# A change to a kernel

A Trainium2 kernel in Tile. Each change is traced through the code before it is run; then its result is given, and at the end why.

## The inputs

From the reference program:

~~~python
kernel_name = 'mk_gnn_preln_d1_gnn_r8_49c34e'
_drawn_inputs = setup_inputs
def setup_inputs(seed: int=0):
    np.random.seed(seed)
    _w = jnp.asarray
    def _rec_inputs():
        import jax
        import jax.numpy as jnp
        _gk = jax.random.key(seed)
        x = -0.000202 + 1 * jax.random.normal(jax.random.fold_in(_gk, 1), (12500, 128), jnp.float32)
        _s = jax.random.randint(jax.random.fold_in(_gk, 2), (200000,), 0, 12500, jnp.int32)
        _d = jax.random.randint(jax.random.fold_in(_gk, 3), (200000,), 0, 12500, jnp.int32)
        _loop = jnp.arange(12500, dtype=jnp.int32)
        src = jnp.concatenate([_s, _d, _loop])
        dst = jnp.concatenate([_d, _s, _loop])
        _o = jnp.argsort(dst, stable=True)
        src = src[_o]
        dst = dst[_o]
        edge_attr_64 = 0.000155561 + 1.00019 * jax.random.normal(jax.random.fold_in(_gk, 11), (412500, 64), jnp.float32)
        return (x, src, dst, edge_attr_64)
    x, src, dst, edge_attr_64 = _rec_inputs()
    def _L0_gnn_setup():
        import jax, jax.numpy as jnp
        import numpy as np
        N_NODES, N_EDGES = (6250, 75000)
        NODE_DIM, EDGE_DIM = (128, 64)
        H, HD = (4, 32)
        key = jax.random.key(seed)
        k = jax.random.split(key, 6)
        node_features = jax.random.normal(k[0], (N_NODES, NODE_DIM), jnp.float32)
        edge_indices = jax.random.randint(k[1], (2, N_EDGES), 0, N_NODES, jnp.int32)
        edge_features = jax.random.normal(k[2], (N_EDGES, EDGE_DIM), jnp.float32)
        W_node = jax.random.normal(k[3], (H * HD, NODE_DIM), jnp.float32) / np.sqrt(NODE_DIM).astype(np.float32)
        W_edge = jax.random.normal(k[4], (H * HD, EDGE_DIM), jnp.float32) / np.sqrt(EDGE_DIM).astype(np.float32)
        a = jax.random.normal(k[5], (H, 3 * HD), jnp.float32)
        return {'node_features': node_features, 'edge_indices': edge_indices, 'edge_features': edge_features, 'W_node': W_node, 'W_edge': W_edge, 'a': a}
    _L0_gnn_all = _L0_gnn_setup()
    _L0_gnn_in = {k: v for k, v in _L0_gnn_all.items() if k in ('W_node', 'W_edge', 'a')}
    del _L0_gnn_all
    return {'x': x, 'src': src, 'dst': dst, 'edge_attr_64': edge_attr_64, 'L0_gnn_W_node': _L0_gnn_in['W_node'], 'L0_gnn_W_edge': _L0_gnn_in['W_edge'], 'L0_gnn_a': _L0_gnn_in['a']}
def setup_inputs(seed=0):
    import zlib
    import numpy as np
    out = dict(_drawn_inputs(seed))
    spreads = {}
    factors = {}
    for name, (base, spread) in spreads.items():
        noise = np.random.default_rng([zlib.crc32(name.encode()), seed]).standard_normal(out[name].shape)
        drawn = base * np.exp(spread * noise) if base else spread * noise
        out[name] = jnp.asarray(drawn.astype(out[name].dtype))
    for name, factor in factors.items():
        out[name] = (out[name] * factor).astype(out[name].dtype)
    return out
~~~

## The kernel

This version passes the check below. Parts that the changes do not touch are left out, as marked.

~~~python
from contextlib import ExitStack
import concourse.bass as bass
import concourse.tile as tile
from concourse import mybir
from concourse.bass import ds
from concourse.masks import make_identity
from concourse._compat import with_exitstack
F32 = mybir.dt.float32
BF16 = mybir.dt.bfloat16
I32 = mybir.dt.int32
AF = mybir.ActivationFunctionType
OP = mybir.AluOpType
AX = mybir.AxisListType
ENG = mybir.EngineType
P = 128
N = 12500
D = 128
E = 412500
K = 64
H = 4
HD = D // H
T = 7
CE = T * P
CT = 2 * T
NCH = -(-E // CE)
LAST = -(-(E - (NCH - 1) * CE) // P)
SB = 4
CB = 2 * SB
NBT = -(-NCH // CB)
NSC = NBT * SB
NC2 = NSC * 2
COLS = NSC * CT
HALF = 4 * P
MB = 2
MC = MB * CB
W = 32
G = 3
NB = -(-N // P)
NQ = NB * (P // W)
GB = 7
XB = 9
XS = 3
R = CB * H
NQT = P // R
AW = HD + 3
HB = HD + 1
EROW = H * AW
ROW = EROW + H
BUF = max(CE, MC * 2 * AW, CB * H * AW)
BANKS = 2
BIG = 2.0**100
EPS = 1e-5
def tiles_of(sc):
    return [T if c < NCH - 1 else LAST for c in (2 * sc, 2 * sc + 1) if c < NCH]
def merges():
    pairs = [(b, b + MB - 1) for b in range(0, NBT - MB, MB)]
    return pairs + [(b, b) for b in range(len(pairs) * MB, NBT)]
def merge_of(b):
    return next((i, j) for i, j in merges() if i <= b <= j)
def chunks_of(first, last):
    return min((last + 1) * CB, NCH) - first * CB
def parts():
    got, b0 = [], 0
    for n in [GB] * 13 + [5, NB - 13 * GB - 5]:
        last = (b0 + n) * P + 2 * W
        b = next((b for _, b in merges() if (b + 1) * CB * CE * N >= last * E), NBT - 1)
        got.append((b0, n, b if b0 + n < NB else NBT - 1))
        b0 += n
    return got
def groups_of(n):
    if n <= 4:
        return [(0, n, 0)]
    return [(0, 4, 0), (n - 4, 4, n - 4)]
# ... lines 74 to 86 left out
):
    nc = tc.nc
    NG = -(-NC2 // P)
    const = ctx.enter_context(tc.tile_pool(name="const", bufs=1))
    dram = ctx.enter_context(tc.tile_pool(name="dram", bufs=1, space=bass.MemoryType.DRAM))
    table = dram.tile([NB * P, ROW], F32, name="table")
    pens = dram.tile([NC2, CE + 1], F32, name="pens")
    ident = const.tile([P, P], F32, name="ident")
    make_identity(nc, ident)
    rsame = const.tile([P, W], F32, name="rsame")
    tsel = const.tile([P, P // W], F32, name="tsel")
    riota = const.tile([P, W], F32, name="riota")
    nc.gpsimd.iota(riota, pattern=[[1, W]], base=0, channel_multiplier=0,
                   allow_small_or_imprecise_dtypes=True)
    eps = const.tile([P, 1], F32, name="eps")
    nc.gpsimd.memset(eps, EPS)
    rcol = const.tile([P, 1], F32, name="rcol")
    floor = const.tile([P, NC2], F32, name="floor")
    acc = const.tile([P, NQ, AW], F32, name="acc")
    lastm = const.tile([P, NC2, 2], F32, name="lastm")
    new = const.tile([P, NC2], F32, name="new")
    nid = const.tile([P, NC2 // 4], F32, name="nid")
    q0 = const.tile([1, NC2], I32, name="q0")
    least_i = const.tile([1, NC2], I32, name="least_i")
    wa3 = const.tile([P, SB, R], F32, name="wa3")
    ext = const.tile([P, NG, 2], F32, name="ext")
    base = const.tile([1, NC2], F32, name="base")
    bad = const.tile([1, NC2], F32, name="bad")
    left_row = const.tile([1, NSC], F32, name="left_row")
    down = const.tile([1, NSC], F32, name="down")
    nc.gpsimd.iota(down, pattern=[[-1, NSC]], base=NSC, channel_multiplier=0,
                   allow_small_or_imprecise_dtypes=True)
    total = const.tile([1, 1], I32, name="total")
    twb = const.tile([P, 2, 2, R], F32, name="twb")
    nc.gpsimd.memset(twb, 0.0)
    gate = const.tile([P, 1], F32, name="gate")
    sums = const.tile([W, 1], F32, name="sums")
    carry_m = const.tile([P, 1], F32, name="carry_m")
    nc.gpsimd.memset(carry_m, 0.0)
    carry = const.tile([P, AW - 1], F32, name="carry")
    nc.gpsimd.memset(carry, 0.0)
    indices = ctx.enter_context(tc.tile_pool(name="indices", bufs=3))
    def index(b):
        got = []
        for what, name in ((src, "src"), (dst, "dst")):
            t = indices.tile([P, SB * CT], I32, name=name)
            nc.sync.dma_start(t, what[:, b * SB * CT:(b + 1) * SB * CT])
            got.append(t)
        return got
    with (
        tc.manual_schedule(),
        tc.tile_pool(name="prep1", bufs=1) as p1,
        tc.tile_pool(name="prep2", bufs=2) as p2,
        tc.tile_pool(name="prep_ps", bufs=2, space=bass.MemoryType.PSUM) as pps,
    ):
        wn = p1.tile([P, D], F32, name="wn")
        nc.scalar.dma_start(wn, w_node)
        we = p1.tile([P, 2, K], F32, name="we")
        for s in range(2):
            nc.scalar.dma_start(we[:, s, :], w_edge)
        ac = p1.tile([P, 3], F32, name="ac")
        nc.scalar.dma_start(ac, a_col)
        first = p1.tile([P, 1], F32, name="first")
        nc.scalar.activation(first, eps, AF.Sqrt)
        pid = p1.tile([P, 1], I32, name="pid")
        nc.gpsimd.iota(pid, pattern=[[0, 1]], base=0, channel_multiplier=1)
        pr = p1.tile([P, 2], I32, name="pr")
        nc.vector.tensor_scalar(pr[:, 0:1], pid, W - 1, None, op0=OP.bitwise_and)
        nc.vector.tensor_scalar(pr[:, 1:2], pid, 5, None, op0=OP.arith_shift_right)
        prf = p1.tile([P, 2], F32, name="prf")
# ... lines 157 to 162 left out
        wall = p1.tile([P, ROW], F32, name="wall")
        nc.gpsimd.memset(wall, 0.0)
        rises, pens_sb = [], []
        def load_extents():
            for g in range(NG):
                n = min(P, NC2 - g * P)
                dch = p1.tile([P, CE], I32, name=f"dch{g}")
                nc.sync.dma_start(dch[:n, :], dstc[g * P:g * P + n, :])
                rise = p1.tile([P, CE - 1], I32, name=f"rise{g}")
                pen = p1.tile([P, CE + 1], F32, name=f"pen{g}")
                nc.gpsimd.memset(pen, -BIG)
                rises.append((dch, rise))
                pens_sb.append(pen)
        def extent(g):
            n = min(P, NC2 - g * P)
            (dch, rise), pen = rises[g], pens_sb[g]
            nc.vector.tensor_tensor(rise[:n, :], dch[:n, 1:], dch[:n, :CE - 1], op=OP.subtract)
            nc.vector.tensor_scalar(pen[:n, 1:CE], rise[:n, :], 0.0, -BIG, op0=OP.not_equal, op1=OP.mult)
            nc.sync.dma_start(pens[g * P:g * P + n, :], pen[:n, :])
            nc.vector.tensor_reduce(ext[:n, g, 0:1], dch[:n, :], AX.X, OP.min)
            nc.vector.tensor_reduce(ext[:n, g, 1:2], rise[:n, :], AX.X, OP.min)
        class Rows:
            pass
        sizes = [XS, 2 * XS] + [XB] * ((NB - 3 * XS) // XB)
        sizes += [2 * XS, NB - sum(sizes) - 2 * XS]
        def load_rows(b0, n):
            full = min(n, (N - b0 * P) // P)
            s = Rows()
            s.b0, s.n = b0, n
            s.x = p2.tile([P, XB, D], F32, name="xg", bufs=5)
            nc.sync.dma_start(s.x[:, :full, :],
                              x[b0 * P:(b0 + full) * P, :].rearrange("(b p) d -> p b d", p=P))
            if full < n:
                nc.gpsimd.memset(s.x[:, full, :], 0.0)
                rest = N - (b0 + full) * P
                nc.sync.dma_start(s.x[:rest, full, :], x[(b0 + full) * P:N, :])
            s.stats = p2.tile([P, XB, 2, 3], F32, name="stats", bufs=5)
            s.units = []
            for i0 in range(0, n, XS):
                u = Rows()
                u.s, u.i0, u.m = s, i0, min(XS, n - i0)
                s.units.append(u)
            return s
        def measure(u):
            s = u.s
            for i in range(u.i0, u.i0 + u.m):
                nc.vector.bn_stats(s.stats[:, i, :, :].rearrange("p a b -> p (a b)"), s.x[:, i, :])
            if u is not s.units[-1]:
                return
            n = s.n
            tot = p2.tile([P, XB, 2], F32, name="tot", bufs=5)
            nc.vector.tensor_tensor(tot[:, :n, :], s.stats[:, :n, 0, 1:], s.stats[:, :n, 1, 1:], op=OP.add)
            dif = p2.tile([P, XB], F32, name="dif", bufs=5)
            nc.vector.tensor_tensor(dif[:, :n], s.stats[:, :n, 0, 1], s.stats[:, :n, 1, 1], op=OP.subtract)
            nc.vector.scalar_tensor_tensor(dif[:, :n], dif[:, :n], D / 4.0, dif[:, :n], op0=OP.mult, op1=OP.mult)
            nc.vector.tensor_tensor(dif[:, :n], dif[:, :n], tot[:, :n, 1], op=OP.add)
            s.mean2, s.var = tot[:, :n, 0], dif[:, :n]
            measured.append(s)
        def root(s):
            n = s.n
            s.rstd = p2.tile([P, XB], F32, name="rstd", bufs=5)
            nc.scalar.activation(s.rstd[:, :n], s.var, AF.Sqrt, bias=eps, scale=1.0 / D)
            rooted.append(s)
        def deviate(s):
            n = s.n
            nc.vector.reciprocal(s.rstd[:, :n], s.rstd[:, :n])
            s.shift = p2.tile([P, XB], F32, name="shift", bufs=5)
            nc.vector.scalar_tensor_tensor(s.shift[:, :n], s.mean2, -0.5, s.rstd[:, :n], op0=OP.mult, op1=OP.mult)
        def normalize(u):
            s = u.s
            u.hn = p2.tile([P, XS, D], F32, name="hn", bufs=3)
            for i in range(u.m):
                k = slice(u.i0 + i, u.i0 + i + 1)
                if i == XS - 1 and u.i0 < 2 * XS:
                    nc.vector.tensor_scalar(u.hn[:, i, :], s.x[:, k, :].rearrange("p b d -> p (b d)"),
                                            s.rstd[:, k], s.shift[:, k], op0=OP.mult, op1=OP.add)
                else:
                    nc.scalar.activation(u.hn[:, i, :], s.x[:, k, :].rearrange("p b d -> p (b d)"), AF.Identity,
                                         scale=s.rstd[:, k], bias=s.shift[:, k])
        def turn(u):
            pt = pps.tile([P, XS, P], F32, name="pt")
            for i in range(u.m):
                nc.tensor.transpose(pt[:, i, :], u.hn[:, i, :], ident)
            u.pt = pt
        def keep_turned(u):
            u.hT = p2.tile([P, XS, P], F32, name="hT", bufs=3)
            nc.vector.tensor_scalar(u.hT[:, :u.m, :], u.pt[:, :u.m, :], 0.0, None, op0=OP.max)
        def project(u):
            u.ph = pps.tile([P, XS, ROW], F32, name="ph")
            for i in range(u.m):
                nc.tensor.matmul(u.ph[:, i, :], u.hT[:, i, :], wall, start=True, stop=True)
        def keep_rows(u):
            s = u.s
            if u is s.units[0]:
                s.rows = p2.tile([P, XB, ROW], F32, name="rows")
            rows = s.rows[:, u.i0:u.i0 + u.m, :]
            nc.scalar.copy(rows, u.ph[:, :u.m, :])
            nc.gpsimd.memset(rows[:, :, :EROW].rearrange("p b (h k) -> p b h k", h=H)[:, :, :, HD:HD + 2], 1.0)
            return s if u is s.units[-1] else None
        def write(s):
            nc.scalar.dma_start(table[s.b0 * P:(s.b0 + s.n) * P, :].rearrange("(b p) c -> p b c", p=P),
                                s.rows[:, :s.n, :])
        starts = [sum(sizes[:i]) for i in range(len(sizes))]
        groups, units, measured, rooted = [], [], [], []
        def load_next():
            if len(groups) < len(sizes):
                s = load_rows(starts[len(groups)], sizes[len(groups)])
                groups.append(s)
                units.extend(s.units)
        for _ in range(5):
            load_next()
        ahead = 8
        for u in units[:ahead - 2]:
            measure(u)
            for s in rooted:
                deviate(s)
            rooted.clear()
            for s in measured:
                root(s)
            measured.clear()
        a_diag = p1.tile([P, 3, H], F32, name="a_diag")
        nc.vector.tensor_tensor(a_diag, ac[:, :, None].to_broadcast([P, 3, H]),
                                tsel[:, None, :].to_broadcast([P, 3, H]), op=OP.mult)
        pw = pps.tile([P, D], F32, name="pw", bufs=1)
        nc.tensor.transpose(pw, wn, ident)
        wall_h = wall[:, :EROW].rearrange("p (h k) -> p h k", h=H)
        nc.vector.tensor_copy(wall_h[:, :, :HD], pw.rearrange("p (h d) -> p h d", h=H))
        pa = pps.tile([P, 2 * H], F32, name="pw", bufs=1)
        nc.tensor.matmul(pa, wn, a_diag[:, 0:2, :].rearrange("p j h -> p (j h)"), start=True, stop=True)
        nc.vector.tensor_copy(wall_h[:, :, AW - 1], pa[:, :H])
        nc.vector.tensor_copy(wall[:, EROW:], pa[:, H:])
        full = None
        k = -2
        while k < len(units):
            for s in rooted:
                deviate(s)
            rooted.clear()
            if 0 <= k:
                project(units[k])
            if k + 2 < len(units):
                normalize(units[k + 2])
            for s in measured:
                root(s)
            measured.clear()
            if full:
                write(full)
            if k + 2 < len(units):
                turn(units[k + 2])
                u = units[k + 2]
                if u is u.s.units[-1]:
                    load_next()
            full = keep_rows(units[k]) if 0 <= k else None
            if k + ahead < len(units):
                measure(units[k + ahead])
            if k + 2 < len(units):
                keep_turned(units[k + 2])
            if k == 4:
                early = [index(b) for b in range(2)]
                load_extents()
            k += 1
        write(full)
        nc.scalar.copy(acc.rearrange("p q d -> p (q d)"), carry_m.to_broadcast([P, NQ * AW]))
        pe = pps.tile([P, H], F32, name="pw", bufs=1)
        nc.tensor.matmul(pe, we.rearrange("p s k -> p (s k)"), a_diag[:, 2, :], start=True, stop=True)
        for s in range(2):
            for j in range(SB):
                at = (2 * j + s) * H
                nc.vector.tensor_copy(wa3[s * K:(s + 1) * K, j, at:at + H], pe[s * K:(s + 1) * K, :])
        for g in range(NG):
            extent(g)
        pb = [pps.tile([P, NC2], F32, name=f"pb{k}", bufs=1) for k in range(2)]
        for k in range(2):
            for g in range(NG):
                n = min(P, NC2 - g * P)
                nc.tensor.matmul(pb[k][:, g * P:g * P + n], ext[:n, g, k:k + 1].to_broadcast([n, P]),
                                 ident[:n, :n], start=True, stop=True)
        low = p1.tile([P, NC2], F32, name="low")
        nc.vector.tensor_copy(low, pb[0])
        top = p1.tile([P, NC2], F32, name="top")
        nc.vector.tensor_tensor_scan(top, low, low, 0.0, op0=OP.max, op1=OP.max)
        off = p1.tile([P, NC2], F32, name="off")
        nc.vector.tensor_tensor(off, low, top, op=OP.is_lt)
        nc.vector.scalar_tensor_tensor(off, pb[1], 0.0, off, op0=OP.is_lt, op1=OP.max)
        nc.vector.tensor_copy(bad, off[0:1, :])
        nc.vector.scalar_tensor_tensor(base, bad, -float(W), low[0:1, :], op0=OP.mult, op1=OP.add)
        nc.vector.scalar_tensor_tensor(floor, off, -1e6, low, op0=OP.mult, op1=OP.add)
        bi = p1.tile([P, NC2], I32, name="bi")
        nc.vector.tensor_copy(bi, top)
        nc.vector.tensor_copy(least_i, bi[0:1, :])
        bl = p1.tile([P, NC2], I32, name="bl")
        nc.vector.tensor_scalar(bl, bi, 5, None, op0=OP.arith_shift_right)
        nc.vector.tensor_copy(q0, bl[0:1, :])
        qn = p1.tile([P, NC2], F32, name="qn")
        nc.vector.tensor_copy(qn, bl)
        bm = p1.tile([P, NC2], F32, name="bm")
        nc.vector.tensor_scalar(bl, bi, W - 1, None, op0=OP.bitwise_and)
        nc.vector.tensor_copy(bm, bl)
        later = p1.tile([P, NC2], F32, name="later")
# ... lines 361 to 364 left out
        last = p1.tile([P, NC2], F32, name="last")
        nc.vector.memset(last, 1.0)
        nc.vector.tensor_copy(last[:, :NCH - 1], new[:, 1:NCH])
        nc.vector.tensor_scalar(new[:, 1:], new[:, 1:], -BIG, None, op0=OP.mult)
        nc.vector.tensor_tensor(lastm[:, :, 1], last, later, op=OP.mult)
        nc.vector.tensor_tensor(lastm[:, :, 0], last, lastm[:, :, 1], op=OP.subtract)
        for a in range(4):
            r = slice(a * W, (a + 1) * W)
# ... lines 373 to 375 left out
    work = stack.enter_context(tc.tile_pool(name="work", bufs=1))
    even = stack.enter_context(tc.tile_pool(name="even", bufs=1))
    ps = stack.enter_context(tc.tile_pool(name="ps", bufs=1, space=bass.MemoryType.PSUM))
    bank = ps.tile([P, T * R + W + GB * 4 + NC2 // 4], F32, name="exr")
    ex_ps = bank[:, :T * R].rearrange("p (t r) -> p t r", t=T)
    rows_ps = bank[:, T * R:T * R + W]
    em_ps = bank[:, T * R + W:T * R + W + GB * 4]
    nid_ps = bank[:, T * R + W + GB * 4:]
    nc.scalar.copy(rows_ps, riota)
    nc.scalar.copy(nid_ps, nid)
    hot = work.tile([P, T, CB, W], F32, name="hot")
    class Batch:
        pass
    def load(s):
        c0 = s.b * CB
        s.eft = work.tile([P, SB, CE], F32, name="eft")
        nc.sync.dma_start(s.eft, ef[s.b * SB:(s.b + 1) * SB, :, :].rearrange("j p e -> p j e"))
        s.mem = work.tile([P, 2, CE], F32, name="mem")
        for k in range(2):
            rows = dstc[c0 + 4 * k:c0 + 4 * k + 4, :]
            nc.sync.dma_start(s.mem[:, k, :].bitcast(I32), rows[:, None, :].to_broadcast([4, W, CE]))
        _, at = nc.values_load_multi_w_load_instructions(
            least_i[0:1, c0:c0 + CB], engines=[ENG.SP], min_val=0, max_val=NB * P - W,
            skip_runtime_bounds_check_because="a dst is at most N, and N + W at most NB * P")
        for i, v in enumerate(at):
            r = (i % 4) * W
            nc.sync.dma_start(twb[r:r + W, s.b % 2, i // 4, i * H:(i + 1) * H], table[ds(v, W), EROW:])
        s.hs = (work if s.b % 2 else even).tile([P, SB * CT, ROW], F32, name="hs")
        s.tiles = []
        for t in range(T):
            for sc in range(s.b * SB, (s.b + 1) * SB):
                held = tiles_of(sc) + [0, 0]
                for c in range(2):
                    i = (sc - s.b * SB) * CT + c * T + t
                    if t < held[c]:
                        s.tiles.append(i)
                    else:
                        nc.vector.memset(s.hs[:, i, :], 0.0)
    def gather(s, sums=None):
        if sums is not None:
            nc.gpsimd.tensor_copy(gate[:W, :], sums)
        for i in s.tiles:
            nc.gpsimd.indirect_dma_start(
                out=s.hs[:, i, :], out_offset=None, in_=table[:, :],
                in_offset=bass.IndirectOffsetOnAxis(ap=s.src[:, i:i + 1], axis=0))
    def load_pen(s):
        s.pen = work.tile([R, CE + 1], F32, name="pen")
        rows = pens[s.b * CB:(s.b + 1) * CB, :]
        nc.sync.dma_start(s.pen, rows[:, None, :].to_broadcast([CB, H, CE + 1]))
    def begin(s):
        for k in range(2):
            pair = 2 * s.b + k
            nc.vector.tensor_tensor(s.mem[:, k, :], s.mem[:, k, :].bitcast(I32),
                                    nid_ps[:, pair:pair + 1].to_broadcast([P, CE]), op=OP.is_equal)
        s.z = ps.tile([R, CE], F32, name="z")
        for part in (slice(0, HALF), slice(HALF, CE)):
            for j in range(SB):
                nc.tensor.matmul(s.z[:, part], wa3[:, j, :], s.eft[:, j, part], start=(j == 0), stop=False)
        for part in (slice(0, HALF), slice(HALF, CE)):
            for k in range(2):
                nc.tensor.matmul(s.z[:, part], twb[:, s.b % 2, k, :], s.mem[:, k, part], start=False,
                                 stop=(k == 1))
        dk = work.tile([P, SB * CT], I32, name="dk")
        nc.vector.tensor_scalar(dk, s.dst, W - 1, None, op0=OP.bitwise_and)
        key = work.tile([P, SB * CT], F32, name="key")
        nc.vector.tensor_tensor(key.rearrange("p (c t) -> p c t", t=T), s.dst.rearrange("p (c t) -> p c t", t=T),
                                floor[:, s.b * CB:(s.b + 1) * CB, None].to_broadcast([P, CB, T]), op=OP.subtract)
        nc.vector.tensor_scalar(key, key, float(W), float(W), op0=OP.is_ge, op1=OP.mult)
        nc.vector.tensor_tensor(key, key, dk, op=OP.add)
        for q0 in range(0, s.chunks, 2):
            k = key[:, q0 * T:q0 * T + CT].rearrange("p (q t) -> p q t", t=T)
            nc.vector.tensor_tensor(hot[:, :, q0:q0 + 2, :].rearrange("p t q r -> p q t r"),
                                    rows_ps[:, None, None, :].to_broadcast([P, 2, T, W]),
                                    k[:, :, :, None].to_broadcast([P, 2, T, W]), op=OP.is_equal)
    def weigh(s):
        zst = work.tile([P, T, R], F32, name="zst")
        nc.vector.transpose(zst.rearrange("p t i -> p (t i)"),
                            s.hs[:, :, :EROW].rearrange("p (q t) (h k) -> p t q h k", t=T, h=H)[:, :, :, :, AW - 1])
        att = work.tile([P, BUF], F32, name="a")[:R, :CE]
        def grouped(what, g):
            return what.rearrange("r (t g i) -> r g t i", g=NQT, i=R)[:, g, :, :]
# ... lines 457 to 460 left out
        up = ps.tile([P, BANKS * 512], F32, name="up")[:R, :CE]
        nc.vector.tensor_tensor_scan(up, s.pen[:, :CE], s.z, 0.0, op0=OP.add, op1=OP.max)
        m = work.tile([P, BUF], F32, name="m")[:R, :CE]
        nc.vector.tensor_tensor_scan(m[:, ::-1], s.pen[:, CE:0:-1], up[:, ::-1], 0.0, op0=OP.add, op1=OP.max)
        nc.vector.tensor_tensor(att, s.z, m, op=OP.subtract)
        both = work.tile([P, 2, T, R], F32, name="both")
        for g in range(NQT):
            nc.scalar.activation(both[g * R:(g + 1) * R, 0, :, :], grouped(att, g), AF.Exp)
        for g in range(NQT):
            nc.vector.scalar_tensor_tensor(both[g * R:(g + 1) * R, 1, :, :], grouped(s.pen[:, 1:], g), -1.0 / BIG,
                                           grouped(m, g), op0=OP.mult, op1=OP.mult)
        nc.vector.transpose(ex_ps.rearrange("p t r -> p (t r)"), both[:, 0, :, :].rearrange("p t r -> p (t r)"))
        nc.vector.transpose(s.hs[:, :, :EROW].rearrange("p (q t) (h k) -> p t q h k", t=T, h=H)[:, :, :, :, AW - 1],
                            both[:, 1, :, :].rearrange("p t r -> p (t r)"))
    def scatter(s):
        by_chunk = s.hs[:, :, :EROW].rearrange("p (q t) k -> p q t k", t=T)
        held = [n for j in range(SB) for n in tiles_of(s.b * SB + j)]
        step = G if s.b + 2 < NBT else 1
        for q0 in range(0, s.chunks, step):
            w = min(step, s.chunks - q0)
            for q in range(q0, q0 + w):
                n = held[q]
                rows = by_chunk[:, q, :n, :].rearrange("p t (h k) -> p t h k", h=H)[:, :, :, :HB]
                nc.vector.tensor_tensor(
                    rows, rows, ex_ps[:, :n, q * H:(q + 1) * H, None].to_broadcast([P, n, H, HB]), op=OP.mult)
            pa = ps.tile([P, G * H * AW], F32, name="pa", bufs=2)
            n = held[q0 + w - 1]
            order = [0, *range(n, T if w > 1 else n), *range(1, n)]
            for i in order:
                v = w if i < n else w - 1
                nc.tensor.matmul(pa[:v * W, :v * H * AW], hot[:, i, q0:q0 + v, :].rearrange("p q r -> p (q r)"), by_chunk[:, q0:q0 + v, i, :],
                                 start=(i == order[0]), stop=(i == order[-1]))
            collect(s, q0, w, pa)
    merged = {}
    def collect(s, q0, w, pa):
        first, last = merge_of(s.b)
        if s.b + 2 < NBT and q0 + w == s.chunks:
            nc.scalar.copy(sums, pa[:W, 0:1])
        if s.b == first and q0 == 0:
            n = chunks_of(first, last)
            r = work.tile([P, AW * (MC + 1)], F32, name="r")
            merged["r"] = r[:, :AW * (n + 1)].rearrange("p (d c) -> p d c", d=AW)
        for q in range(w):
            at = 1 + (s.b - first) * CB + q0 + q
            for h in range(H):
                to = merged["r"][h * W:(h + 1) * W, :, at]
                k = (q * H + h) * AW
                if s.b == NBT - 1 and q0 + w == s.chunks and h % 2:
                    nc.vector.tensor_copy(to, pa[q * W:(q + 1) * W, k:k + AW])
                else:
                    nc.scalar.copy(to, pa[q * W:(q + 1) * W, k:k + AW])
    def merge(c0, n):
        r = merged["r"]
        flat = (AW - 1) * (n + 1)
        f = ps.tile([P, BANKS * 512], F32, name="up")[:, :flat].rearrange("p (d c) -> p d c", d=AW - 1)
        nc.vector.memset(f[:, :, 0], 0.0)
        m = r[:, AW - 1, 1:n + 1]
        run = work.tile([P, MC + 1], F32, name="run")
        nc.vector.tensor_copy(run[:, 0:1], carry_m)
        mc = work.tile([P, MC], F32, name="mc")
# ... lines 521 to 524 left out
        dif = work.tile([P, 2, MC], F32, name="dif")
        nc.vector.tensor_tensor(dif[:, 0, :n], run[:, 0:n], run[:, 1:n + 1], op=OP.subtract)
        nc.vector.tensor_tensor(dif[:, 0, :n], dif[:, 0, :n], new[:, c0:c0 + n], op=OP.add)
        nc.vector.tensor_tensor(dif[:, 1, :n], m, run[:, 1:n + 1], op=OP.subtract)
        nc.scalar.activation(f[:, :HD + 1, 1:n + 1], dif[:, 0, None, :n].to_broadcast([P, HD + 1, n]), AF.Exp)
        scale = work.tile([P, MC], F32, name="scale")
        nc.scalar.activation(scale[:, :n], dif[:, 1, :n], AF.Exp)
        nc.vector.tensor_scalar(f[:, HD + 1, 1:n + 1], new[:, c0:c0 + n], 1.0 / BIG, 1.0, op0=OP.mult, op1=OP.add)
        nc.vector.tensor_copy(r[:, :AW - 1, 0], carry)
        part = r[:, :HD + 1, 1:n + 1]
        nc.vector.tensor_tensor(part, part, scale[:, None, :n].to_broadcast([P, HD + 1, n]), op=OP.mult)
        val = work.tile([P, CE], F32, name="up")[:, :flat].rearrange("p (d c) -> p d c", d=AW - 1)
# ... lines 537 to 540 left out
        put = work.tile([P, BUF], F32, name="a")[:, :MC * 2 * AW].rearrange("p (c j d) -> p c j d", c=MC, j=2)
        here = ps.tile([P, MC, 2], F32, name="here")[:, :n, :]
# ... lines 543 to 545 left out
        for k in range(2):
            nc.vector.tensor_tensor(put[:, :n, k, :AW - 1], val[:, :, 1:n + 1].rearrange("p d c -> p c d"),
                                    here[:, :, k:k + 1].to_broadcast([P, n, AW - 1]), op=OP.mult)
        for i0 in range(0, n, CB):
            k = min(CB, n - i0)
            _, got = nc.values_load_multi_w_load_instructions(
                q0[0:1, c0 + i0:c0 + i0 + k], engines=[ENG.DVE], min_val=0, max_val=NQ - 2,
                skip_runtime_bounds_check_because="a dst is at most N, so its column is at most N // W")
            for i, v in enumerate(got):
                cols = acc[:, ds(v, 2), :]
                nc.vector.tensor_tensor(cols, cols, put[:, i0 + i, :, :], op=OP.add)
    def count_windows():
        nc.vector.memset(ext[:, :, 1], 0.0)
        for g in range(NG):
            n = min(P, NC2 - g * P)
            dch = work.tile([P, CE], I32, name="up")
            nc.sync.dma_start(dch[:n, :], dstc[g * P:g * P + n, :])
            nc.vector.tensor_reduce(ext[:n, g, 1:2], dch[:n, :], AX.X, OP.max)
        far = work.tile([P, NG], I32, name="far")
        nc.vector.tensor_tensor(far, ext[:, :, 1], ext[:, :, 0], op=OP.subtract)
        nc.vector.tensor_scalar(far, far, 5, None, op0=OP.arith_shift_right)
        more = work.tile([P, NG], F32, name="more")
        nc.vector.tensor_copy(more, far)
        row = ps.tile([1, NC2], F32, name="here")
        for g in range(NG):
            n = min(P, NC2 - g * P)
            nc.tensor.matmul(row[:, g * P:g * P + n], more[:n, g:g + 1], ident[:n, :n], start=True, stop=True)
        both = work.tile([1, NC2], F32, name="both")
        nc.vector.tensor_tensor(both, row, bad, op=OP.add)
        by_step = both.rearrange("p (s c) -> p s c", c=2)
        nc.vector.tensor_tensor(left_row, by_step[:, :, 0], by_step[:, :, 1], op=OP.max)
        sum_f = work.tile([1, 1], F32, name="sum_f")
        nc.vector.tensor_reduce(sum_f, left_row, AX.X, OP.add)
        need = work.tile([P, CE], F32, name="up")[0:1, :NC2]
        nc.vector.memset(need, 0.0)
        for b0, n, b in parts():
            c = (b + 1) * CB
            if c < NCH:
                nc.vector.memset(need[:, c:c + 1], float((b0 + n) * (P // W)))
        nc.vector.tensor_tensor(both, q0, need, op=OP.is_lt)
        more_f = work.tile([1, 1], F32, name="more_f")
        nc.vector.tensor_reduce(more_f, both, AX.X, OP.add)
        nc.vector.tensor_scalar(more_f, more_f, 1.0, None, op0=OP.min)
        nc.vector.tensor_tensor(total, more_f, sum_f, op=OP.max)
    def finish(pool, psum, tag, em, b0, n, by_act=False):
        q = slice(b0 * 4, (b0 + n) * 4)
        full = min(n, (N - b0 * P) // P)
        left = N - (b0 + full) * P
        xg = pool.tile([P, GB, D], F32, name="xg")
        nc.sync.dma_start(xg[:, :full, :], x[b0 * P:(b0 + full) * P, :].rearrange("(b p) d -> p b d", p=P))
        if full < n:
            nc.vector.memset(xg[:, full, :], 0.0)
            nc.sync.dma_start(xg[:left, full, :], x[(b0 + full) * P:N, :])
        em = em[:, :n * 4]
        nc.scalar.activation(em, acc[:, q, AW - 1], AF.Exp, scale=-1.0)
        rest = pool.tile([P, GB * 4], F32, name="rest")[:, :n * 4]
        nc.vector.tensor_scalar(rest, acc[:, q, HD + 1], -1.0, float(E), op0=OP.mult, op1=OP.add)
        nc.vector.tensor_tensor(em, em, rest, op=OP.mult)
        nc.vector.tensor_tensor(em, em, acc[:, q, HD], op=OP.add)
        nc.vector.reciprocal(em, em)
        wgt = pool.tile([P, BUF], F32, name="a")[:, :GB * 4 * HD].rearrange("p (q d) -> p q d", d=HD)
        nc.vector.tensor_tensor(wgt[:, :n * 4, :], acc[:, q, :HD], em[:, :, None].to_broadcast([P, n * 4, HD]),
                                op=OP.mult)
        w4 = wgt.rearrange("p (b s) d -> p b s d", s=4)
        po = psum.tile([P, 2, 512], F32, name=tag)[:, :, :2 * GB * HD].rearrange("p k (h b d) -> p k h b d", h=2, d=HD)
        for h in range(H):
            for s in range(4):
                if by_act:
                    nc.scalar.copy(po[s * W:(s + 1) * W, h // 2, h % 2, :n, :], w4[h * W:(h + 1) * W, :n, s, :])
                    continue
                nc.tensor.matmul(po[s * W:(s + 1) * W, h // 2, h % 2, :n, :],
                                 ident[:, h * W:(h + 1) * W], w4[:, :n, s, :], start=True, stop=True,
                                 tile_position=(0, s * W))
        for k in range(2):
            cols = xg[:, :n, k * 2 * HD:(k + 1) * 2 * HD].rearrange("p b (h d) -> p h b d", d=HD)
            nc.vector.tensor_tensor(cols, po[:, k, :, :n, :], cols, op=OP.add)
        def store():
            nc.sync.dma_start(out[b0 * P:(b0 + full) * P, :].rearrange("(b p) d -> p b d", p=P), xg[:, :full, :])
            if full < n:
                nc.sync.dma_start(out[(b0 + full) * P:N, :], xg[:left, full, :])
        return store
    batches = {}
    def batch(b):
        if b not in batches:
            s = batches[b] = Batch()
            s.b = b
            s.chunks = min(CB, NCH - b * CB)
        return batches[b]
    stores = []
    with tc.manual_schedule():
        for b in range(-1, NBT):
            if b == -1:
                for k in range(2):
                    batch(k).src, batch(k).dst = early[k]
                load_pen(batch(0))
            elif b + 2 < NBT:
                batch(b + 2).src, batch(b + 2).dst = index(b + 2)
            if b + 1 < NBT:
                load(batch(b + 1))
                gather(batch(b + 1), sums if b >= 1 else None)
            if b >= 0:
                s = batch(b)
                weigh(s)
                if b + 1 < NBT:
                    load_pen(batch(b + 1))
                for store in stores:
                    store()
                stores.clear()
                scatter(s)
            if b + 1 < NBT:
                begin(batch(b + 1))
            if b >= 0:
                first, last = merge_of(b)
                if b == last:
                    merge(first * CB, chunks_of(first, last))
                del batches[b]
            if b == 3:
                count_windows()
            for b0, n, behind in parts():
                if behind == b:
                    stores.append(finish(work, ps, "up", em_ps, b0, n, b + 2 < NBT))
        for store in stores:
            store()
    stack.close()
    stack = ctx.enter_context(ExitStack())
    work = stack.enter_context(tc.tile_pool(name="rest", bufs=1))
    ps = stack.enter_context(tc.tile_pool(name="rest_ps", bufs=1, space=bass.MemoryType.PSUM))
    def window():
        neg_big = work.tile([P, 1], F32, name="neg_big")
        nc.vector.memset(neg_big, -BIG)
        ones = work.tile([1, P], F32, name="ones")
        nc.vector.memset(ones, 1.0)
        rsum = work.tile([P, P // W, W], F32, name="rsum")
        nc.vector.tensor_copy(rsum, rsame[:, None, :].to_broadcast([P, P // W, W]))
        tn = work.tile([P, NB, H], F32, name="tn")
        nc.sync.dma_start(tn, table[:, EROW:].rearrange("(b p) h -> p b h", p=P))
        tq = work.tile([P, NQ], F32, name="tq")
        for s in range(P // W):
            ptn = ps.tile([P, NB], F32, name="pz")
            for h in range(H):
                nc.tensor.matmul(ptn[h * W:(h + 1) * W, :], ident[s * W:(s + 1) * W, s * W:(s + 1) * W],
                                 tn[s * W:(s + 1) * W, :, h], start=True, stop=True,
                                 tile_position=(s * W, h * W))
            nc.vector.tensor_copy(tq.rearrange("p (b s) -> p b s", s=P // W)[:, :, s], ptn)
        hit = work.tile([1, NSC], F32, name="hit")
        nc.vector.scalar_tensor_tensor(hit, left_row, 0.0, down, op0=OP.is_gt, op1=OP.mult)
        first = work.tile([1, 1], F32, name="first")
        nc.vector.tensor_reduce(first, hit, AX.X, OP.max)
        sel = work.tile([1, NSC], F32, name="sel")
        nc.vector.tensor_scalar(sel, down, first, None, op0=OP.is_equal)
        got = work.tile([1, 3], F32, name="got")
        rows = [base.rearrange("p (s c) -> p s c", c=2)[:, :, c] for c in range(2)]
        for i, row in enumerate([left_row] + rows):
            nc.vector.tensor_tensor(hit, sel, row, op=OP.mult)
            nc.vector.tensor_reduce(got[:, i:i + 1], hit, AX.X, OP.add)
        nc.vector.tensor_tensor(left_row, left_row, sel, op=OP.subtract)
        start = work.tile([1, 2], F32, name="start")
        nc.vector.scalar_tensor_tensor(start, got[:, 0:1].to_broadcast([1, 2]), float(W), got[:, 1:3],
                                       op0=OP.mult, op1=OP.add)
        none = work.tile([1, 1], F32, name="none")
        nc.vector.tensor_scalar(none, first, 0.0, 1e6, op0=OP.is_equal, op1=OP.mult)
        nc.vector.tensor_scalar(start, start, none, None, op0=OP.add)
        vals = work.tile([1, 3], I32, name="vals")
        nc.vector.tensor_scalar(first, first, -1.0, float(NSC), op0=OP.mult, op1=OP.add)
        nc.vector.tensor_scalar(vals[:, 0:1], first, float(NSC - 1), None, op0=OP.min)
        low = work.tile([1, 2], F32, name="low")
        nc.vector.tensor_scalar(low, start, float(W * (NQ - 2)), 0.0, op0=OP.min, op1=OP.max)
# ... lines 713 to 717 left out
        eft = work.tile([P, CE], F32, name="eft")
        nc.sync.dma_start(eft, ef[ds(sc, 1), :, :].rearrange("o p e -> p (o e)"))
        src_w = work.tile([P, CT], I32, name="src_w")
        nc.sync.dma_start(src_w, src.rearrange("p (s t) -> p s t", t=CT)[:, ds(sc, 1), :])
        dw = work.tile([P, CT], I32, name="dst_w")
        nc.sync.dma_start(dw, dst.rearrange("p (s t) -> p s t", t=CT)[:, ds(sc, 1), :])
        hs = work.tile([P, CT, ROW], F32, name="hs")
# ... lines 725 to 729 left out
        pst = ps.tile([P, 2], F32, name="pz")
        nc.tensor.matmul(pst, ones, start, start=True, stop=True)
        stc = work.tile([P, 2], F32, name="stc")
        nc.vector.tensor_copy(stc, pst)
        rel = work.tile([P, 2, T], F32, name="rel")
        nc.vector.tensor_tensor(rel, dw.rearrange("p (c t) -> p c t", c=2),
                                stc[:, :, None].to_broadcast([P, 2, T]), op=OP.subtract)
        far = work.tile([P, 2, T], F32, name="far")
# ... lines 738 to 741 left out
        key_w = work.tile([P, CT], F32, name="key_w")
        nc.vector.tensor_tensor(key_w, far.rearrange("p c t -> p (c t)"), dw, op=OP.add)
        sti = work.tile([P, 2], I32, name="sti")
        nc.vector.tensor_copy(sti, stc)
        nc.vector.tensor_scalar(sti, sti, W - 1, None, op0=OP.bitwise_and)
        rem = work.tile([P, 2], F32, name="rem")
        nc.vector.tensor_copy(rem, sti)
        mask = work.tile([P, 2, 2], F32, name="mask")
        nc.vector.tensor_scalar(mask[:, :, 0], rem, rcol, None, op0=OP.is_le)
        nc.vector.tensor_scalar(mask[:, :, 1], rem, rcol, None, op0=OP.is_gt)
        hmask = work.tile([P, 2, H, 2], F32, name="hmask")
        nc.vector.tensor_tensor(hmask, mask[:, :, None, :].to_broadcast([P, 2, H, 2]),
                                tsel[:, None, :, None].to_broadcast([P, 2, H, 2]), op=OP.mult)
        hot = work.tile([P, CT, W], F32, name="hot")
        nc.vector.tensor_tensor(hot, riota[:, None, :].to_broadcast([P, CT, W]),
                                key_w[:, :, None].to_broadcast([P, CT, W]), op=OP.is_equal)
        pen = work.tile([P, CT, W], F32, name="pen")
        nc.scalar.activation(pen, hot, AF.Identity, scale=BIG, bias=neg_big)
        pz = ps.tile([P, CE], F32, name="pz2")
        for part in (slice(0, HALF), slice(HALF, CE)):
            nc.tensor.matmul(pz[:W, part], wa3[:, 0, :], eft[:, part], start=True, stop=True)
        ze = work.tile([W, CE], F32, name="ze")
        nc.vector.tensor_copy(ze, pz[:W, :])
        pzt = ps.tile([P, T, W], F32, name="pz")
        for t in range(T):
            nc.tensor.transpose(pzt[:, t, :], ze[:, t * P:(t + 1) * P], ident[:W, :W])
        z = work.tile([P, CT, H], F32, name="z")
# ... lines 769 to 773 left out
        pt = ps.tile([P, 4, P], F32, name="pt")
# ... lines 775 to 777 left out
        hot_t = work.tile([P, 4, P], F32, name="hot_t")
        nc.scalar.copy(hot_t, pt)
        fade = work.tile([P, 2, 2], F32, name="fade")
        d = work.tile([P, 2, 2, H, 2], F32, name="d")
        for c in range(2):
            g = work.tile([P, T, H, W], F32, name="g")
# ... lines 784 to 786 left out
            pg = ps.tile([P, T * P], F32, name="pg")
            for i in range(T):
                nc.tensor.transpose(pg[:, i * P:(i + 1) * P], g[:, i, :, :].rearrange("p h r -> p (h r)"), ident)
            zmax = work.tile([P, 1], F32, name="zmax")
# ... lines 791 to 793 left out
            u = work.tile([P, 2], F32, name="u")
            nc.vector.scalar_tensor_tensor(u, tt, zmax, mask[:, c, :], op0=OP.add, op1=OP.mult)
            tm = work.tile([P, 2, 2], F32, name="tm")
# ... lines 797 to 803 left out
        dr = work.tile([P, 2, 2 * H], F32, name="dr")
        nc.vector.tensor_reduce(dr, d.rearrange("p c k h j -> p c (k h) j"), AX.X, OP.add)
        pe = ps.tile([P, CT + 2, 2 * H], F32, name="pe")
# ... lines 807 to 809 left out
        bd = work.tile([P, 2, 4, 2 * H], F32, name="bd")
# ... lines 811 to 817 left out
        att = work.tile([P, CT, H], F32, name="att")
# ... lines 819 to 824 left out
        pa = ps.tile([P, 2, H * AW], F32, name="pa")
        pas = work.tile([P, 2, H * AW], F32, name="pas")
        t2 = ps.tile([P, 2, AW], F32, name="pt")
# ... lines 828 to 840 left out
        for c in range(2):
            cols = acc[:, ds(q[c], 2), :AW - 1]
            t3 = work.tile([P, 2, AW - 1], F32, name="t3")
# ... lines 844 to 848 left out
        rest = work.tile([1, 1], F32, name="left")
        nc.vector.tensor_reduce(rest, left_row, AX.X, OP.max)
        done = work.tile([1, 1], I32, name="done")
        nc.vector.tensor_scalar(done, rest, 0.0, None, op0=OP.is_le)
        rounds = nc.values_load(done[0:1, 0:1], min_val=0, max_val=1)
        with tc.For_i(0, rounds, 1):
            for b0 in range(0, NB, GB):
                finish(work, ps, "pg", ps.tile([P, GB * 4], F32, name="pz"), b0, min(GB, NB - b0))()
# ... lines 857 to 859 left out
def kernel(x, src, dst, edge_attr_64, L0_gnn_W_node, L0_gnn_W_edge, L0_gnn_a):
# ... lines 861 to 863 left out
    def padded(v, fill):
        full = np.full((NC2 * CE,) + v.shape[1:], fill, v.dtype)
        full[:E] = v
        return full
# ... lines 868 to 882 left out
    args = [nc.dram_tensor(f"in_{k}", v.shape, mybir.dt.from_np(v.dtype), kind="ExternalInput").ap()
            for k, v in arrays.items()]
    args.append(nc.dram_tensor("out_0", (N, D), F32, kind="ExternalOutput").ap())
# ... lines 886 to 890 left out
~~~

## The check

Each version is built for the chip and then run in the instruction-level simulator with its race detector on. The run must end, and the outputs must be finite and agree with the reference within bounds. A version can fail by a data race, a semaphore race, a deadlock, NaN or inf, wrong values, a read of memory that it has not written, or a refusal by the build. The simulator fills memory that was never written with NaN and refuses most reads of bytes that still belong to an earlier tile. Tile gives a tile its slot at its first write; tiles of one tag take their slots in the order in which the code first writes them, while other ready work may be reordered; a deadlock over slots is found when the kernel is built. The race detector takes semaphore waits and drains, with what follows from them, as order. Queue order serves between TensorE's matmuls and transposes, except in the row-tile case below; on another engine it does not order a compute instruction's write after an earlier compute instruction's read, whatever the distance. It also counts as data races, when nothing orders them, two engines on one PSUM bank and 32-partition quadrant, reads included; two matmuls from different row tiles of one tiling mode into one bank and quadrant; and two Pool instructions in which different Q7 cores both read or both write the same 16 partitions, the cores being counted from each operand's start partition. A wait on an engine's compute instruction covers its earlier compute instructions. Most reads of SBUF or PSUM bytes last written under another tensor's name are refused, padding included.

## Change 1, to the kernel above

~~~diff
--- before.py
+++ after.py
@@ -176,7 +176,7 @@
         def extent(g):
             n = min(P, NC2 - g * P)
             (dch, rise), pen = rises[g], pens_sb[g]
-            nc.vector.tensor_tensor(rise[:n, :], dch[:n, 1:], dch[:n, :CE - 1], op=OP.subtract)
+            nc.vector.tensor_tensor(rise[:n, :], dch[:n, 1:], shifted[g][:n, :], op=OP.subtract)
             nc.vector.tensor_scalar(pen[:n, 1:CE], rise[:n, :], 0.0, -BIG, op0=OP.not_equal, op1=OP.mult)
             nc.sync.dma_start(pens[g * P:g * P + n, :], pen[:n, :])
             nc.vector.tensor_reduce(ext[:n, g, 0:1], dch[:n, :], AX.X, OP.min)
@@ -254,7 +254,7 @@
         def keep_rows(u):
             s = u.s
             if u is s.units[0]:
-                s.rows = p2.tile([P, XB, ROW], F32, name="rows")
+                s.rows = p2.tile([P, XB, ROW], F32, name="rows", bufs=3)
             rows = s.rows[:, u.i0:u.i0 + u.m, :]
             nc.scalar.copy(rows, u.ph[:, :u.m, :])
             nc.gpsimd.memset(rows[:, :, :EROW].rearrange("p b (h k) -> p b h k", h=H)[:, :, :, HD:HD + 2], 1.0)
@@ -321,6 +321,12 @@
                 load_extents()
             k += 1
         write(full)
+        shifted = []
+        for g in range(NG):
+            n = min(P, NC2 - g * P)
+            shifted.append(pps.tile([P, 1024], F32, name="dst", bufs=1)[:, :CE - 1])
+            nc.scalar.copy(shifted[g][:n, :], rises[g][0][:n, :CE - 1])
+            extent(g)
         nc.scalar.copy(acc.rearrange("p q d -> p (q d)"), carry_m.to_broadcast([P, NQ * AW]))
         pe = pps.tile([P, H], F32, name="pw", bufs=1)
         nc.tensor.matmul(pe, we.rearrange("p s k -> p (s k)"), a_diag[:, 2, :], start=True, stop=True)
@@ -328,8 +334,6 @@
             for j in range(SB):
                 at = (2 * j + s) * H
                 nc.vector.tensor_copy(wa3[s * K:(s + 1) * K, j, at:at + H], pe[s * K:(s + 1) * K, :])
-        for g in range(NG):
-            extent(g)
         pb = [pps.tile([P, NC2], F32, name=f"pb{k}", bufs=1) for k in range(2)]
         for k in range(2):
             for g in range(NG):
@@ -427,7 +431,7 @@
             pair = 2 * s.b + k
             nc.vector.tensor_tensor(s.mem[:, k, :], s.mem[:, k, :].bitcast(I32),
                                     nid_ps[:, pair:pair + 1].to_broadcast([P, CE]), op=OP.is_equal)
-        s.z = ps.tile([R, CE], F32, name="z")
+        s.z = ps.tile([P, 1024], F32, name="z")[:R, :CE]
         for part in (slice(0, HALF), slice(HALF, CE)):
             for j in range(SB):
                 nc.tensor.matmul(s.z[:, part], wa3[:, j, :], s.eft[:, j, part], start=(j == 0), stop=False)
@@ -472,6 +476,7 @@
         nc.vector.transpose(ex_ps.rearrange("p t r -> p (t r)"), both[:, 0, :, :].rearrange("p t r -> p (t r)"))
         nc.vector.transpose(s.hs[:, :, :EROW].rearrange("p (q t) (h k) -> p t q h k", t=T, h=H)[:, :, :, :, AW - 1],
                             both[:, 1, :, :].rearrange("p t r -> p (t r)"))
+    LATE = (NCH - 1) % CB // 2
     def scatter(s):
         by_chunk = s.hs[:, :, :EROW].rearrange("p (q t) k -> p q t k", t=T)
         held = [n for j in range(SB) for n in tiles_of(s.b * SB + j)]
@@ -479,11 +484,17 @@
         for q0 in range(0, s.chunks, step):
             w = min(step, s.chunks - q0)
             for q in range(q0, q0 + w):
+                if s.b == NBT - 1 and q == LATE:
+                    for part in put_off:
+                        stores.append(finish(work, ps, "z", em_ps, *part, True, late))
                 n = held[q]
                 rows = by_chunk[:, q, :n, :].rearrange("p t (h k) -> p t h k", h=H)[:, :, :, :HB]
                 nc.vector.tensor_tensor(
                     rows, rows, ex_ps[:, :n, q * H:(q + 1) * H, None].to_broadcast([P, n, H, HB]), op=OP.mult)
             pa = ps.tile([P, G * H * AW], F32, name="pa", bufs=2)
+            if s.b == NBT - 1 and q0 + w == s.chunks:
+                for add in late:
+                    add()
             n = held[q0 + w - 1]
             order = [0, *range(n, T if w > 1 else n), *range(1, n)]
             for i in order:
@@ -587,7 +598,7 @@
         nc.vector.tensor_reduce(more_f, both, AX.X, OP.add)
         nc.vector.tensor_scalar(more_f, more_f, 1.0, None, op0=OP.min)
         nc.vector.tensor_tensor(total, more_f, sum_f, op=OP.max)
-    def finish(pool, psum, tag, em, b0, n, by_act=False):
+    def finish(pool, psum, tag, em, b0, n, by_act=False, late=None):
         q = slice(b0 * 4, (b0 + n) * 4)
         full = min(n, (N - b0 * P) // P)
         left = N - (b0 + full) * P
@@ -616,9 +627,14 @@
                 nc.tensor.matmul(po[s * W:(s + 1) * W, h // 2, h % 2, :n, :],
                                  ident[:, h * W:(h + 1) * W], w4[:, :n, s, :], start=True, stop=True,
                                  tile_position=(0, s * W))
-        for k in range(2):
-            cols = xg[:, :n, k * 2 * HD:(k + 1) * 2 * HD].rearrange("p b (h d) -> p h b d", d=HD)
-            nc.vector.tensor_tensor(cols, po[:, k, :, :n, :], cols, op=OP.add)
+        def add():
+            for k in range(2):
+                cols = xg[:, :n, k * 2 * HD:(k + 1) * 2 * HD].rearrange("p b (h d) -> p h b d", d=HD)
+                nc.vector.tensor_tensor(cols, po[:, k, :, :n, :], cols, op=OP.add)
+        if late is None:
+            add()
+        else:
+            late.append(add)
         def store():
             nc.sync.dma_start(out[b0 * P:(b0 + full) * P, :].rearrange("(b p) d -> p b d", p=P), xg[:, :full, :])
             if full < n:
@@ -631,7 +647,7 @@
             s.b = b
             s.chunks = min(CB, NCH - b * CB)
         return batches[b]
-    stores = []
+    stores, put_off, late = [], [], []
     with tc.manual_schedule():
         for b in range(-1, NBT):
             if b == -1:
@@ -662,7 +678,9 @@
             if b == 3:
                 count_windows()
             for b0, n, behind in parts():
-                if behind == b:
+                if behind == b == NBT - 2:
+                    put_off.append((b0, n))
+                elif behind == b:
                     stores.append(finish(work, ps, "up", em_ps, b0, n, b + 2 < NBT))
         for store in stores:
             store()
~~~

### Trace

1. The diff in order.
   - `extent` now reads `shifted[g]` in place of `dch[:n, :CE - 1]`.
   - SBUF tag `rows` in `p2` goes from 2 to 3 buffers.
   - After `write(full)`, a loop over g makes PSUM tile `dst` in `pps` ([P, 1024] F32, bufs=1), fills it by a ScalarE copy and calls `extent(g)`.
   - The old `extent` loop is removed.
   - `s.z` becomes [P, 1024] sliced to [:R, :CE], tag `z`.
   - `LATE` is added. `scatter` runs `finish(..., "z", ...)` for `put_off` at q == LATE of the last batch, and runs the `late` adds before its last matmuls.
   - `finish` can defer its add.
   - The part with `behind == b == NBT - 2` is put off.

2. Constants. CE = 896 and NCH = ceil(412500/896) = 461. LAST = ceil(340/128) = 3. NBT = ceil(461/8) = 58, NSC = 232, NC2 = 464, NG = 4. AW = 35, EROW = 140, ROW = 144. NB = 98, NQ = 392.

3. `extent` and its new operand. `shifted` is a local assigned before the first `extent` call, so the closure finds it. `nc.scalar.copy(shifted[g][:n, :], rises[g][0][:n, :CE - 1])` converts int32 to fp32. A dst is at most 12500, so the value is exact. The write is 4 bytes wide, as the Trainium skill's PSUM page asks of ScalarE. VectorE then takes one PSUM input and one SBUF input, which is within that page's limit of one PSUM tensor input. For g = 0 to 2, n = 128; for g = 3, n = 80. Exactly the rows copied are read. The operand is legal and written.

4. Slot of `dst`. bufs=1, and `extent(g)` reads tile g before tile g+1 is first written, so the loop does not block on its own slot. `ext` is read by the `pb` matmuls afterwards, as before. `rise` and `pen` have their own tags per g. The order is sound.

5. Does `pps` still fit in PSUM? The skill's PSUM page gives 8 banks of 2 KiB per partition, and a PSUM tile is padded to whole banks. Tags follow `name`: `pw`, `pa` and `pe` share the tag "pw". The sum:
   - `pt` [P, 3, 128] F32 = 1536 B, 1 bank, 2 buffers: 2 banks.
   - `ph` [P, 3, 144] F32 = 1728 B, 1 bank, 2 buffers: 2 banks.
   - `pw`: at most 512 B, bufs=1: 1 bank.
   - `pb0`, `pb1`: 464 × 4 = 1856 B, bufs=1 each: 2 banks.
   - Before the change: 7 banks, 14336 B.
   - `dst` [P, 1024] F32 = 4096 B, bufs=1: 2 banks.
   - After the change: 9 banks, 18432 B against 16384 B.

   Could `dst` share another tag's slots? Its name occurs nowhere else in `pps`; the `dst` index tiles are in the SBUF pool `indices`. Could the lifetimes save it? `pt` and `ph` are dead by then, but a tag keeps its N slots in the pool, and `pt`, `ph`, `pw`, `pb0` and `pb1` are all tags of the same pool. The main PSUM pool opens only after this one closes, so nothing else can be given up. The pool exceeds PSUM by one bank.

6. SBUF growth. `rows` gains 9 × 144 × 4 = 5184 B. `const` is near 74 KiB, `acc` being 54880 B of it. The extents take about 43 KB, the NC2 rows about 17 KB, `xg` 23040 B, `hn` and `hT` 9216 B, and `rows` 15552 B. The sum is near 190 KB, well below about 208 KiB. Closed.

7. Main PSUM pool. `exr` = 224 + 32 + 28 + 116 = 400 words, 1 bank. `z` takes 2, `up` 2, `pa` 2 × 1 (1680 B) and `here` 1. The total is 8 banks. The new `z` shape is still 2 banks, and `finish` with tag "z" asks for [P, 2, 512], the same 4096 B. This pool fits exactly.

8. `put_off`. `merges()` gives pairs up to (54, 55), then (56, 56) and (57, 57). Part (91, 5): last = 96·128 + 64 = 12352, which needs b + 1 ≥ 56.87, so b = 56 = NBT − 2. Part (84, 7) gives 11712, so b = 53. Part (96, 2) has b = 57. Thus `put_off` = [(91, 5)]. `LATE` = 460 % 8 // 2 = 2, and the last batch has 5 chunks with step 1, so `finish` runs at q = 2. `z` of batch 57 was last read in `weigh(57)`, and "a" likewise. The adds run at q0 = 4, before the last matmuls. `acc` received merge 56 before that. The values are those wanted.

9. Does `xg` survive until its store? In `work` (bufs=1) `xg` of part (91, 5) is written at q = 2 of batch 57. The `for store in stores: store()` of that batch ran before `scatter`, so this store stays in the list. The parts loop of b = 57 then calls `finish(work, ps, "up", em_ps, 96, 2, False)`, whose first act is a DMA into a new `xg`. The old `xg` is still to be read by its store, which is issued only in the loop after all batches. The second `xg` therefore needs a slot released by a DMA that the code issues later on the same SP queue, under `manual_schedule`. Before the change, the store of part (91, 5) was issued in iteration 57 ahead of the second `xg`. This is a slot cycle, found at build time if the build gets that far.

10. Left-out lines. Parts of `kernel`, `load` (lines near the preparation), `merge` and `weigh` are omitted. They could only add PSUM tags, not remove the six printed, so step 5 does not hang on them.

11. Weighing. Two faults stand, both at build time: a preparation PSUM pool of 9 banks where 8 exist, and a slot cycle on `xg` in the last batch. The space fault belongs to the earlier pool and holds for every schedule. It is expected first, as a refusal for lack of PSUM space. If the allocator reused slots of dead tags, the `xg` deadlock would be the next failure.

Verdict before the run: the build refuses it (chance of passing: 4 in 100).

### Result

The version was refused by the build.

~~~text
ValueError: Not enough space for pool "prep_ps" with 18 kb per partition, max_allocated=0 in MemoryType.PSUM. There was 8 banks left
  Pool allocated at kernel.py:140
  line 905, in kernel: kernel_body(tc, *args)
~~~

## Trying a fix

Step 5 found it: "prep_ps" with 18 kb is 9 banks against the 8 left. The pair pb0 and pb1 must share the two banks of tag "dst". Step 9 found the hidden cycle on "xg": the put-off store must be issued before the next finish.

~~~diff
--- before.py
+++ after.py
@@ -335,5 +335,6 @@
                 at = (2 * j + s) * H
                 nc.vector.tensor_copy(wa3[s * K:(s + 1) * K, j, at:at + H], pe[s * K:(s + 1) * K, :])
-        pb = [pps.tile([P, NC2], F32, name=f"pb{k}", bufs=1) for k in range(2)]
+        pb_banks = pps.tile([P, 2, 512], F32, name="dst", bufs=1)
+        pb = [pb_banks[:, k, :NC2] for k in range(2)]
         for k in range(2):
             for g in range(NG):
@@ -496,4 +497,7 @@
                 for add in late:
                     add()
+                for store in stores:
+                    store()
+                stores.clear()
             n = held[q0 + w - 1]
             order = [0, *range(n, T if w > 1 else n), *range(1, n)]
~~~

The preparation pool becomes 2 + 2 + 1 + 2 = 7 banks. The matmuls into pb need every extent, so the shared slot is free by then, and each half keeps its own bank. The put-off store now follows its adds and precedes the second xg load, so that slot can be released. The main pool stays at 8 banks. The remaining risk is an unseen SBUF total or a race around the late part in tag "z" and em_ps. Chance of passing: 83 in 100.

The patched version passed the check.

The run confirms that the patched version builds and passes; it was not run on a chip. The patch cures the space fault by needing fewer banks. No run tested the store hunk alone. The forecast's "need every extent" is false of the first matmul, which reads only `ext` for g = 0; the slot of `dst` makes it wait for the last subtraction. Only that possible overlap is given up, and the change is kept.

## Why change 1 failed

The rule that decides the case is that, without `offset=`, each tag keeps its own slots, in whole banks, for as long as its pool is open; the Trainium skill's PSUM page gives 8 banks of 2 KiB per partition for all of them. Before the change these lines were safe because the preparation pool had no tag `dst` and needed only 7 banks. For `xg` the rule is that a slot's last reader must be issued before the next tile's first write; issuing each store in the following iteration ensured that.

On a chip. The build refuses this version, so no program exists and nothing reaches a chip.

The trace in hindsight. The verdict before the run was right. Step 5 decided it, and its sum holds, as do those of steps 7 and 8.

Step 9 named a second fault: `xg` of the part (91, 5) is still unstored when the part (96, 2) writes a new one. The build stopped earlier, so no run showed it. The patched version runs the pending stores and `stores.clear()` before its last matmuls, and it passed; that agrees with step 9 but does not prove it. Step 10 lists `load` among the functions with omitted lines, which is false: `load` is printed whole, and the omitted lines lie in the preparation, `weigh`, `merge`, `window` and `kernel`, among others. Its conclusion stands, since the message's size matches the printed tags. The pass also bears out the fit of the main pool in step 7.

To carry over. When a change adds a PSUM tile under a new name, and as here no tile uses `offset=` and no PSUM tensor lies outside the pools, sum the banks of every tag in that pool and in any other PSUM pool open at the same time, rounded up to whole banks and multiplied by its bufs, against 8, however short the tile's life. When a store is put off, also check that it is issued before the first write of the tile that takes over its slot, which with bufs=1 is the next tile of its tag.
